# A change to a kernel

A Trainium2 kernel in raw Bass. Each change is traced through the code before it is run; then its result is given, and at the end why.

## The inputs

From the reference program:

~~~python
kernel_name = 'mk_conv_preact_d4_conv_nchw64_r2_b1ac08'
~~~

The reference program's inputs, by name, type and shape:

~~~text
x: float32 [32, 32, 56, 56]
L0_conv_W: float32 [56, 56]
L1_conv_spatial_weight: float32 [25]
L2_conv_w: float32 [1, 1, 3]
L3_conv_temperature: float32 [4, 1, 1]
L3_conv_w_qkv: float32 [160, 32]
L3_conv_w_dw3: float32 [160, 1, 3, 3]
L3_conv_w_dw5: float32 [160, 1, 5, 5]
L3_conv_w_dw7: float32 [160, 1, 7, 7]
L3_conv_w_fuse: float32 [160, 480]
L3_conv_b_fuse: float32 [160]
L3_conv_w_proj: float32 [32, 32]
~~~

## The kernel

This version passes the check below. Parts that the changes do not touch are left out, as marked.

~~~python
from contextlib import ExitStack
import numpy as np
import concourse.bass as bass
from concourse import mybir
B, C, H, W = 32, 32, 56, 56
N = H * W
P = 128
TB = P // C
T = B // TB
CS = C // 2
UB = P // CS
U = B // UB
R1 = 2
HP = H + 2 * R1
R3 = 3
WP = W + 2 * R3
XPN = WP * WP + 4
O = 5 * C
NG = 2 * 7
NF = 4
SEG = N // NF
TC = 112
NM = SEG // TC
EPS_GN = 1e-5
ARENA = 48400
# ... lines 26 to 51 left out
def size(piece):
    return piece[1] * piece[4] * piece[6]
# ... lines 54 to 69 left out
def packed_view(buf, at, piece, unit):
    _, nb, sb, _, ng, sg, w, _ = piece
    r = buf[:, at * unit:(at + size(piece)) * unit]
    if sg == 0:
        return r if sb == 0 else r.rearrange("p (b k) -> p b k", b=nb)
    if sb == 0:
        return r.rearrange("p (g k) -> p g k", g=ng)
    return r.rearrange("p (b g k) -> p b g k", b=nb, g=ng)
def placed(stages):
    out, at = [], 0
    for pieces in stages:
        rows, here = [], 0
        for piece in pieces:
            rows.append((piece, here))
            here += size(piece)
        out.append((at, rows, here))
        at += here
    return out, at
ROW_NET, ROW_PAIRS = placed(network(N))
IMG_NET, IMG_PAIRS = placed(network(H))
TMP = max(max(n for _, _, n in ROW_NET), W * max(n for _, _, n in IMG_NET))
HALF_TAPS = [(0, 1), (0, 2)] + [(dh, dw) for dh in (1, 2) for dw in range(-2, 3)]
def tap(dh, dw):
    return (dh + R1) * (2 * R1 + 1) + dw + R1
def program(nc, x, wdct_t, keep, ident_in, same_batch, same_head, shifts, sw, gate_w, temp,
            wqkv, dw3, dw5, dw7, fuse_t, bias_in, proj_t, out):
    f32, u8 = mybir.dt.float32, mybir.dt.uint8
    ALU, ACT, AX = mybir.AluOpType, mybir.ActivationFunctionType, mybir.AxisListType
    ctx = ExitStack()
    with ctx:
        img = nc.dram_tensor("img", (2, B, N), f32).ap()
        ydct = nc.dram_tensor("ydct", (B, 2, N), f32).ap()
        x3d = nc.dram_tensor("x3d", (B * C, N), f32).ap()
        xpad = nc.dram_tensor("xpad", (B * C, XPN), f32).ap()
        words = nc.dram_tensor("words", (5, B * C, N), f32).ap()
        prodd = nc.dram_tensor("prodd", (B * C, N), f32).ap()
        rd = nc.dram_tensor("rd", (B * C, N), f32).ap()
        row_masks = nc.dram_tensor("row_masks", (T, P, ROW_PAIRS), u8).ap()
        img_masks = nc.dram_tensor("img_masks", (U * 2, P, IMG_PAIRS * W), u8).ap()
# ... lines 109 to 112 left out
        prod_t = prodd.rearrange("(t p) n -> t p n", p=P)
        ydct_t = ydct.rearrange("(t b) c n -> t b c n", b=TB)
        xpad_u = xpad.rearrange("(u b c) n -> u b c n", b=UB, c=C)
        xpad_b = xpad.rearrange("(b c) n -> b c n", c=C)
# ... lines 117 to 119 left out
        out_u = out.rearrange("(u b c) n -> u b c n", b=UB, c=C)
        out_tb = out.rearrange("(t b c) n -> t b c n", b=TB, c=C)
        rd_tb = rd.rearrange("(t b c) n -> t b c n", b=TB, c=C)
        def sb(name, shape, dt=f32):
            return ctx.enter_context(nc.sbuf_tensor(name, shape, dt))
# ... lines 125 to 127 left out
        head1 = sb("head1", [P, P])
        convm = sb("convm", [P, P])
        wt = sb("wt", [P, NG, O])
        projm = sb("projm", [P, P])
        bias = sb("bias", [P, 2])
        tempc = sb("tempc", [P, 1])
        small = sb("small", [P, 64])
        stats = sb("stats", [P, 7, 6])
        psum = ctx.enter_context(nc.psum_tensor("psum", [P, 8, 512], f32))
        def take(state, cols):
            at = state[0]
            state[0] += cols
            assert state[0] <= ARENA, state
            return arena[:, at:at + cols]
        sems = {}
        def sem(name):
            if name not in sems:
                sems[name] = ctx.enter_context(nc.semaphore(name))
            return sems[name]
        round_done = sem("round_done")
        go = {n: sem("go_" + n) for n in ("pe", "act", "dve", "pool")}
        def end_round(eng, name):
            eng.drain().then_inc(round_done, 1)
            eng.wait_ge(go[name], 1)
            eng.sem_clear(go[name])
        def close_round(sp, used):
            sp.wait_ge(round_done, len(go))
            for s in used:
                sp.sem_clear(s)
            sp.sem_clear(round_done)
            for n in go:
                sp.sem_inc(go[n], 1)
        def newton(link, root, square, spare):
            link(nc.vector.tensor_tensor(spare, root, root, ALU.mult))
            link(nc.vector.scalar_tensor_tensor(out=spare, in0=spare, scalar=-0.5, in1=square,
                                                op0=ALU.mult, op1=ALU.mult))
            link(nc.vector.scalar_tensor_tensor(out=root, in0=spare, scalar=1.5, in1=root,
                                                op0=ALU.add, op1=ALU.mult))
        s_const, s_rows, s_imgw, s_img, s_ydct = (sem(n) for n in (
            "s_const", "s_rows", "s_imgw", "s_img", "s_ydct"))
# ... lines 168 to 183 left out
        NI = 2 * B
# ... lines 185 to 195 left out
        def setup_sync(sp):
# ... lines 197 to 207 left out
            for g, (c0, cn) in enumerate(parts):
                for j in range(4):
                    sp.dma_start(wqz[g][0:cn, j, C * j:C * j + C], wqkv[c0:c0 + cn, :]).then_inc(s_const, 16)
            for b in range(TB):
                sp.dma_start(projm[C * b:C * b + C, C * b:C * b + C], proj_t).then_inc(s_const, 16)
            for c in range(2):
# ... lines 214 to 224 left out
        def setup_vector(dve):
            done = [0]
            def link(ins):
                done[0] += 1
                ins.then_inc(s_chain, 1)
                dve.wait_ge(s_chain, done[0])
# ... lines 231 to 236 left out
            link(last)
            link(nc.vector.bn_aggr(small[0:NI, 0:2], stats[0:NI].rearrange("p a b -> p (a b)")))
            nc.vector.tensor_scalar_add(small[0:NI, 2:3], small[0:NI, 1:2], EPS_GN).then_inc(s_sq_in, 1)
            dve.wait_ge(s_sq_out, 1)
            link(nc.vector.reciprocal(small[0:NI, 4:5], small[0:NI, 3:4]))
            newton(link, small[0:NI, 4:5], small[0:NI, 2:3], small[0:NI, 5:6])
            nc.vector.tensor_scalar(rows2[0:NI, :], rows2[0:NI, :], small[0:NI, 0:1], small[0:NI, 4:5],
                                    ALU.subtract, ALU.mult).then_inc(s_norm, 1)
            dve.wait_ge(s_const, 16 * CONSTS)
            nc.vector.tensor_copy(masks[0:H, 0, 0:2 * 8 * W], keep_f[0:H])
            link(nc.vector.tensor_scalar_mul(swc, swc, 0.5))
            for k in range(25):
                nc.vector.tensor_scalar_mul(diag[:, k, :], ident[:, :], swc[:, k:k + 1])
            link(nc.vector.tensor_scalar_mul(convm[:, :], shf[:, 0, :], gwc[:, 0:1]))
            for j in (1, 2):
                link(nc.vector.scalar_tensor_tensor(out=convm[:, :], in0=shf[:, j, :], scalar=gwc[:, j:j + 1],
                                                    in1=convm[:, :], op0=ALU.mult, op1=ALU.add))
            for size_, col, j in ((7, 34, 2), (5, 9, 1), (3, 0, 0)):
                edge = (7 - size_) // 2
                for g, (_, cn) in enumerate(parts):
                    for ky in range(size_):
                        for kx in range(size_):
                            k = (ky + edge) * 7 + kx + edge
                            at = col + ky * size_ + kx
                            if size_ == 7:
                                last = nc.vector.tensor_scalar_mul(fs[g][0:cn, k, :], fz[g][0:cn, j, :],
                                                                   dws[g][0:cn, at:at + 1])
                            else:
                                last = nc.vector.scalar_tensor_tensor(
                                    out=fs[g][0:cn, k, :], in0=fz[g][0:cn, j, :], scalar=dws[g][0:cn, at:at + 1],
                                    in1=fs[g][0:cn, k, :], op0=ALU.mult, op1=ALU.add)
                if size_ == 3:
                    last.then_inc(s_taps, 1)
                else:
                    link(last)
            dve.wait_ge(s_dct1, 8)
# ... lines 273 to 279 left out
        def setup_scalar(act):
            act.wait_ge(s_sq_in, 1)
            nc.scalar.activation(small[0:NI, 3:4], small[0:NI, 2:3], ACT.Sqrt).then_inc(s_sq_out, 1)
            for i in range(8):
                act.wait_ge(s_dct1, i + 1)
                nc.scalar.activation(imgt[0:H, 8 * i:8 * i + 8, :],
                                     psum[0:H, i % 4, 0:448].rearrange("p (i j) -> p i j", j=W), ACT.Copy).then_inc(s_dct1c, 1)
            for g in range(NG):
                act.wait_ge(s_wmm, g + 1)
                nc.scalar.activation(wt[:, g, :], psum[:, g % 4, 0:O], ACT.Copy).then_inc(s_wcp, 1)
        def setup_tensor(pe):
            pe.wait_ge(s_const, 16 * CONSTS)
            pe.wait_ge(s_img, 32)
            for i in range(8):
                if i >= 4:
                    pe.wait_ge(s_dct1c, i - 3)
                for a in range(8):
                    last = nc.tensor.matmul(psum[0:H, i % 4, a * W:(a + 1) * W], imgs[0:H, 8 * i + a, :],
                                            wdct[0:H, :], start=True, stop=True)
                last.then_inc(s_dct1, 1)
            for i in range(8):
                pe.wait_ge(s_dct1c, i + 1)
                if i >= 4:
                    pe.wait_ge(s_dct2c, i - 3)
                for a in range(8):
                    last = nc.tensor.matmul(psum[0:H, 4 + i % 4, a * W:(a + 1) * W], imgt[0:H, 8 * i + a, :],
                                            wdct[0:H, :], start=True, stop=True)
                last.then_inc(s_dct2, 1)
            pe.wait_ge(s_taps, 1)
            for g in range(NG):
                if g >= 4:
                    pe.wait_ge(s_wcp, g - 3)
                mm = []
                for j in range(4):
                    dx = 4 * (g % 2) + j
                    if dx < 7:
                        for q, (_, cn) in enumerate(parts):
                            mm.append((wqz[q][0:cn, j, :], fs[q][0:cn, (g // 2) * 7 + dx, :]))
                for n, (a, b) in enumerate(mm):
                    last = nc.tensor.matmul(psum[:, g % 4, 0:O], a, b, start=(n == 0), stop=(n == len(mm) - 1))
                last.then_inc(s_wmm, 1)
        CONSTS = 11 + 2 * 6 + 8 + TB
        NWD = 5
        a_x, a_y, a_st3, a_stp = sem("a_x"), sem("a_y"), sem("a_st3"), sem("a_stp")
        a_ch, a_sqi, a_sqo, a_norm = sem("a_ch"), sem("a_sqi"), sem("a_sqo"), sem("a_norm")
        a_sq, a_n2, a_n2e, a_nrm, a_nt = sem("a_sq"), sem("a_n2"), sem("a_n2e"), sem("a_nrm"), sem("a_nt")
        a_wide, a_rt, a_rni, a_sp = sem("a_wide"), sem("a_rt"), sem("a_rni"), sem("a_sp")
        a_g0, a_q, a_pr, a_dot, a_s, a_g, a_acc, a_half = (sem(n) for n in (
            "a_g0", "a_q", "a_pr", "a_dot", "a_s", "a_g", "a_acc", "a_half"))
        a_yv, a_yc, a_e, a_x3, a_xp = sem("a_yv"), sem("a_yc"), sem("a_e"), sem("a_x3"), sem("a_xp")
        a_sems = [a_x, a_y, a_st3, a_stp, a_ch, a_sqi, a_sqo, a_norm, a_sq, a_n2, a_n2e, a_nrm, a_nt, a_wide, a_rt,
                  a_rni, a_sp, a_g0, a_q, a_pr, a_dot, a_s, a_g, a_acc, a_half, a_yv, a_yc, a_e, a_x3, a_xp]
        st = [a_free]
        xt = [take(st, N) for _ in range(2)]
        yt = take(st, N)
        xn = [take(st, HP * HP).rearrange("p (h w) -> p h w", w=HP) for _ in range(2)]
        rn = take(st, HP * HP).rearrange("p (h w) -> p h w", w=HP)
        EH = H // 2 + R1
        NH = len(HALF_TAPS)
        NT = 2 * NH
        w_at = st[0]
        prd = [take(st, EH * W) for _ in range(2)]
        qq = [take(st, EH * W) for _ in range(2)]
        ss = [take(st, (EH + R1) * HP).rearrange("p (h w) -> p h w", w=HP) for _ in range(2)]
        g_at = st[0]
        gg = [take(st, N // 2) for _ in range(4)]
        xp = take(st, XPN)
        g0 = take(st, N)
        NB = N // TC
        n2p = psum[0:TC, 7, 0:NB * TB]
        nr, nt, n2 = (take(st, NB * TB)[0:TC] for _ in range(3))
        spread = NB * TB * C
        wide = [arena[0:TC, at:at + spread].rearrange("p (k c) -> p k c", c=C) for at in (w_at, g_at)]
        xi = [v[:, R1:R1 + H, R1:R1 + W] for v in xn]
        rni = rn[:, R1:R1 + H, R1:R1 + W]
        xpi = xp[:, 0:WP * WP].rearrange("p (h w) -> p h w", w=WP)[:, R3:R3 + H, R3:R3 + W]
        A_INIT = sem("a_init")
        GATE_AT, NORM_AT = 4, 16
        END_SLOTS = 8
        def rect(v, r0, rows, dh, dw):
            return v[:, r0 + dh:r0 + dh + rows, R1 + dw:R1 + dw + W]
        def img3(v):
            return v.rearrange("p (h w) -> p h w", w=W)
        def a_sync(sp, end, start, k):
            if end is not None:
                sp.wait_ge(a_x3, 1)
                sp.dma_start(x3_t[end], xt[k]).then_inc(a_st3, 16)
                sp.wait_ge(a_xp, 1)
                sp.dma_start(xpad_t[end], xp).then_inc(a_stp, 16)
                sp.wait_ge(a_st3, 16)
            if start is not None:
                sp.dma_start(xt[k], x_t[start]).then_inc(a_x, 16)
                for b in range(TB):
                    sp.dma_start(yt[C * b:C * b + 2, :], ydct_t[start, b]).then_inc(a_y, 16)
                sp.wait_ge(a_x, 16)
                sp.wait_ge(a_y, 16 * TB)
            if end is not None:
                sp.wait_ge(a_stp, 16)
        def a_pool(pool):
            pool.wait_ge(a_rni, 7)
            for g in range(NT):
                dh, dw = HALF_TAPS[g % NH]
                r0 = (H // 2) * (g // NH)
                if g >= 2:
                    pool.wait_ge(a_s, g - 1)
                nc.gpsimd.tensor_tensor(img3(qq[g % 2]), rect(rn, r0, EH, 0, 0), rect(rn, r0, EH, dh, dw),
                                        ALU.mult).then_inc(a_q, 1)
        class Chain:
            def __init__(self, dve):
                self.dve, self.done, self.norms = dve, 0, 0
            def link(self, ins):
                self.done += 1
                ins.then_inc(a_ch, 1)
                self.dve.wait_ge(a_ch, self.done)
            def moments(self, x):
                for i in range(7):
                    last = nc.vector.bn_stats(stats[:, i, :], x[:, i * 448:(i + 1) * 448])
                self.link(last)
                self.link(nc.vector.bn_aggr(small[:, 0:2], stats[:, :, :].rearrange("p a b -> p (a b)")))
                nc.vector.tensor_scalar_add(small[:, 2:3], small[:, 1:2], EPS_GN).then_inc(a_sqi, 1)
            def normalise(self, dst, x):
                self.norms += 1
                self.dve.wait_ge(a_sqo, self.norms)
                self.link(nc.vector.reciprocal(small[:, 4:5], small[:, 3:4]))
                newton(self.link, small[:, 4:5], small[:, 2:3], small[:, 5:6])
                return nc.vector.tensor_scalar(dst, img3(x), small[:, 0:1], small[:, 4:5], ALU.subtract, ALU.mult)
        def a_end_vector(chain, k):
            dve, link, x = chain.dve, chain.link, xt[k]
            chain.moments(x)
            yield
            link(chain.normalise(xi[k], x))
            yield
            link(nc.vector.tensor_reduce(small[:, 10:11], xi[k], AX.XY, ALU.add))
            link(nc.vector.tensor_scalar(small[:, 11:12], small[:, 10:11], 0.0, 2.0 / N, ALU.is_ge, ALU.mult))
            nc.vector.tensor_scalar_add(small[:, 12:13], small[:, 11:12], -1.0 / N).then_inc(a_yv, 1)
            yield
            yield
            yield
            dve.wait_ge(a_e, 1)
            link(nc.vector.tensor_scalar_add(small[:, 14:15], small[:, 13:14], 1.0))
            link(nc.vector.reciprocal(small[:, 15:16], small[:, 14:15]))
            nc.vector.scalar_tensor_tensor(out=img3(x), in0=xi[k], scalar=small[:, 15:16], in1=img3(x),
                                           op0=ALU.mult, op1=ALU.add).then_inc(a_x3, 1)
            dve.wait_ge(a_x3, 1)
            yield
            chain.moments(x)
            yield
            chain.normalise(xpi, x).then_inc(a_xp, 1)
            yield
        def a_start_vector(chain, k):
            dve, link, x = chain.dve, chain.link, xt[k]
            for _ in range(3):
                yield
            dve.wait_ge(a_x, 16)
            dve.wait_ge(a_y, 16 * TB)
            link(nc.vector.tensor_tensor(x, x, yt, ALU.add))
            yield
            chain.moments(x)
            yield
            chain.normalise(xi[k], x).then_inc(a_norm, 1)
            for _ in range(6):
                yield
            dve.wait_ge(a_nrm, 1)
            link(nc.vector.tensor_scalar_max(nr, nr, 1e-18))
            link(nc.vector.reciprocal(nr, nr))
            newton(link, nr, n2, nt)
            link(nc.vector.tensor_tensor(nt, nr, nr, ALU.mult))
            nc.vector.scalar_tensor_tensor(out=nt, in0=nt, scalar=1e8, in1=n2, op0=ALU.min,
                                           op1=ALU.mult).then_inc(a_nt, 1)
            yield
        def a_vector(chain, k, beside):
            dve = chain.dve
            for i in range(7):
                dve.wait_ge(a_sp, i + 1)
                rows = slice(8 * i, 8 * i + 8)
                nc.vector.scalar_tensor_tensor(out=img3(g0)[:, rows, :],
                                               in0=psum[:, i, 0:448].rearrange("p (h w) -> p h w", w=W), scalar=1.0,
                                               in1=xi[k][:, rows, :], op0=ALU.add, op1=ALU.mult).then_inc(a_g0, 1)
            def products(g):
                dh, dw = HALF_TAPS[g % NH]
                r0 = (H // 2) * (g // NH)
                if g >= 2:
                    dve.wait_ge(a_dot, g - 1)
                nc.vector.tensor_tensor(img3(prd[g % 2]), rect(xn[k], r0, EH, 0, 0), rect(xn[k], r0, EH, dh, dw),
                                        ALU.mult).then_inc(a_pr, 1)
            products(0)
            for g in range(NT):
                dh, dw = HALF_TAPS[g % NH]
                r0 = (H // 2) * (g // NH)
                if g + 1 < NT:
                    products(g + 1)
                dve.wait_ge(a_dot, g + 1)
                dve.wait_ge(a_q, g + 1)
                if g >= 2:
                    dve.wait_ge(a_g, g - 1)
                s = ss[g % 2]
                for i in range(4):
                    rows = min(8, EH - 8 * i)
                    c = slice(448 * i, 448 * i + W * rows)
                    last = nc.vector.scalar_tensor_tensor(
                        out=s[:, 8 * i:8 * i + rows, R1:R1 + W], in0=img3(qq[g % 2][:, c]), scalar=1e8,
                        in1=psum[:, 4 + i, 0:W * rows].rearrange("p (h w) -> p h w", w=W), op0=ALU.min, op1=ALU.mult)
                last.then_inc(a_s, 1)
                dve.wait_ge(a_s, g + 1)
                if g >= 2:
                    dve.wait_ge(a_acc, g - 1)
                r = r0 + R1
                nc.vector.scalar_tensor_tensor(out=img3(gg[2 * (g % 2)]), in0=rect(s, R1, H // 2, 0, 0), scalar=1.0,
                                               in1=rect(xn[k], r, H // 2, dh, dw), op0=ALU.add, op1=ALU.mult)
                nc.vector.scalar_tensor_tensor(out=img3(gg[2 * (g % 2) + 1]), in0=rect(s, R1, H // 2, -dh, -dw),
                                               scalar=1.0, in1=rect(xn[k], r, H // 2, -dh, -dw),
                                               op0=ALU.add, op1=ALU.mult).then_inc(a_g, 1)
                next(beside, None)
                if g % NH == NH - 1:
                    dve.wait_ge(a_acc, g + 1)
                    for i in range(4):
                        at = (N // 2) * (g // NH) + 392 * i
                        last = nc.vector.tensor_tensor(xt[k][:, at:at + 392], xt[k][:, at:at + 392],
                                                       psum[:, i, 0:392], ALU.add)
                    last.then_inc(a_half, 1)
            for _ in beside:
                pass
        def a_spread_scalar(act):
            for v, out_ in ((nr, wide[0]), (nt, wide[1])):
                nc.scalar.activation(out_, v.unsqueeze(2).to_broadcast([TC, NB * TB, C]), ACT.Copy).then_inc(a_wide, 1)
            for i in range(7):
                act.wait_ge(a_rt, i + 1)
                nc.scalar.activation(rni[:, 8 * i:8 * i + 8, :],
                                     psum[:, i, 0:448].rearrange("p (h w) -> p h w", w=W), ACT.Copy).then_inc(a_rni, 1)
        def a_root_scalar(act, n):
            act.wait_ge(a_sqi, n)
            nc.scalar.activation(small[:, 3:4], small[:, 2:3], ACT.Sqrt).then_inc(a_sqo, 1)
        def a_end_scalar(act):
            a_root_scalar(act, 1)
            act.wait_ge(a_yc, 1)
            nc.scalar.activation(small[:, 13:14], psum[:, 7, 0:1], ACT.Exp, scale=-1.0).then_inc(a_e, 1)
            a_root_scalar(act, 2)
        def a_start_scalar(act, k, norms, taps):
            a_root_scalar(act, norms + 1)
            act.wait_ge(a_norm, 1)
            if taps:
                act.wait_ge(a_acc, NH + 1)
            nc.scalar.activation(img3(g0), xi[k], ACT.Square).then_inc(a_sq, 1)
            act.wait_ge(a_n2, 1)
            nc.scalar.activation(n2, n2p, ACT.Copy).then_inc(a_n2e, 1)
            act.wait_ge(a_n2e, 1)
            nc.scalar.activation(nr, n2, ACT.Sqrt).then_inc(a_nrm, 1)
        def a_gate_tensor(pe):
            pe.wait_ge(a_yv, 1)
            nc.tensor.matmul(psum[:, 7, 0:1], convm[:, :], small[:, 12:13], start=True, stop=True).then_inc(a_yc, 1)
            pe.wait_ge(a_e, 1)
        def a_norm_tensor(pe):
            pe.wait_ge(a_sq, 1)
            for k in range(NB):
                last = nc.tensor.matmul(n2p[:, TB * k:TB * k + TB], g0[:, TC * k:TC * k + TC], ones4[:, 0::C],
                                        start=True, stop=True)
            last.then_inc(a_n2, 1)
            pe.wait_ge(a_n2e, 1)
        def a_tensor(pe, ends, starts):
            for q, done_ in enumerate((a_rt, a_sp)):
                pe.wait_ge(a_wide, q + 1)
                for i in range(7):
                    if q:
                        pe.wait_ge(a_rni, i + 1)
                    for j in range(4):
                        at = TB * (4 * i + j)
                        last = nc.tensor.transpose(psum[:, i, TC * j:TC * j + TC],
                                                   wide[q][:, at:at + TB, :].rearrange("p b c -> p (b c)"),
                                                   ident[0:TC, 0:TC])
                    last.then_inc(done_, 1)
            def dots(g):
                pe.wait_ge(a_pr, g + 1)
                if g:
                    pe.wait_ge(a_s, g)
                for i in range(4):
                    n = W * min(8, EH - 8 * i)
                    last = nc.tensor.matmul(psum[:, 4 + i, 0:n], ones4, prd[g % 2][:, 448 * i:448 * i + n],
                                            start=True, stop=True)
                last.then_inc(a_dot, 1)
            pe.wait_ge(a_g0, 7)
            dots(0)
            for g in range(NT):
                dh, dw = HALF_TAPS[g % NH]
                if (ends and g == GATE_AT) or (starts and g == NORM_AT):
                    pe.wait_ge(a_s, g + 1)
                    if g == GATE_AT:
                        a_gate_tensor(pe)
                    else:
                        a_norm_tensor(pe)
                if g + 1 < NT:
                    dots(g + 1)
                if g == NH:
                    pe.wait_ge(a_half, 1)
                if g % NH == 0:
                    for i in range(4):
                        at = (N // 2) * (g // NH) + 392 * i
                        nc.tensor.matmul(psum[:, i, 0:392], diag[:, tap(0, 0), :], g0[:, at:at + 392],
                                         start=True, stop=False)
                pe.wait_ge(a_g, g + 1)
                for n, kk in enumerate((tap(dh, dw), tap(-dh, -dw))):
                    for i in range(4):
                        last = nc.tensor.matmul(psum[:, i, 0:392], diag[:, kk, :],
                                                gg[2 * (g % 2) + n][:, 392 * i:392 * i + 392],
                                                start=False, stop=(g % NH == NH - 1 and n == 1))
                last.then_inc(a_acc, 1)
        def a_init(dve):
            for v in (*xn, *ss):
                nc.vector.memset(v, 0.0)
            nc.vector.memset(rn, 1.0)
            nc.vector.memset(xp, 0.0)
            nc.vector.memset(yt, 1e-8).then_inc(A_INIT, 1)
            dve.wait_ge(A_INIT, 1)
        def a_round_scalar(act, k, ends, starts):
            a_spread_scalar(act)
            if ends:
                a_end_scalar(act)
            if starts:
                a_start_scalar(act, 1 - k, 2 if ends else 0, True)
            end_round(act, "act")
        def a_round_vector(dve, k, ends, starts):
            chain = Chain(dve)
            def beside():
                if ends:
                    yield from a_end_vector(chain, 1 - k)
                else:
                    for _ in range(END_SLOTS):
                        yield
                if starts:
                    yield from a_start_vector(chain, 1 - k)
            a_vector(chain, k, beside())
            end_round(dve, "dve")
        def a_round_tensor(pe, ends, starts):
            a_tensor(pe, ends, starts)
            end_round(pe, "pe")
        def a_round_pool(pool):
            a_pool(pool)
            end_round(pool, "pool")
# ... lines 617 to 624 left out
        SI = len(IMG_NET)
        def turned(v):
            return v.rearrange("p (h w) -> p w h", w=W)
        def b_load(sp, u, dst, loaded):
            for b in range(UB):
                sp.dma_start(dst[CS * b:CS * b + CS, :], xpad_u[u, b, 0:CS]).then_inc(loaded, 16)
        def b_begin(sp):
            b_load(sp, 0, bin_, b_in)
            b_load(sp, 0, bx, b_out)
        def b_sync(sp, u, beside, more=True):
            count = [0] * 4
            for d in range(2):
                for s, (at, _, n) in enumerate(IMG_NET):
# ... lines 638 to 643 left out
                    if q % 3 == 2:
                        next(beside, None)
                    if q == 5 and more:
                        sp.wait_ge(b_cp, 1)
                        sp.sem_clear(b_in)
# ... lines 649 to 659 left out
        def unpaired(rows, n):
# ... lines 661 to 668 left out
            for i in sorted(free):
                if runs and runs[-1][1] == i:
                    runs[-1][1] = i + 1
                else:
                    runs.append([i, i + 1])
            return runs
        def b_scalar(act, beside):
            act.wait_ge(b_in, 16 * UB)
            nc.scalar.activation(img3(bk[0]), bini, ACT.Copy).then_inc(b_cp, 1)
            for d in range(2):
# ... lines 679 to 682 left out
                for s, (_, rows, _) in enumerate(IMG_NET):
# ... lines 684 to 691 left out
                    if runs:
                        ins.then_inc(b_cp, 1)
                    else:
                        act.sem_inc(b_cp, 1)
                    if q % 3 == 2:
# ... lines 697 to 727 left out
        WORD_AT = [1, 2, 3, 4]
        CROWS = 8
        CCH = H // CROWS
        xpad_tb = xpad.rearrange("(t b c) n -> t b c n", b=TB, c=C)
        words_tb = words.rearrange("w (t b c) n -> w t b c n", b=TB, c=C)
        def c_sync(sp, t, bs):
            def load(b):
                for j in range(4):
                    sp.dma_start(cx[b % 2][C * j:C * j + C, :],
                                 xpad_tb[t, bs[b], :, j:j + WP * WP]).then_inc(c_in[b % 2], 16)
# ... lines 738 to 750 left out
        def c_tensor(pe, images):
            n = 0
            for b in range(images):
                pe.wait_ge(c_in[b % 2], 64 * (b // 2 + 1))
                xv = cx[b % 2].rearrange("p (h w) -> p h w", w=WP)
                for r in range(CCH):
                    for m, (o0, on) in enumerate(parts):
                        if n >= 2:
                            pe.wait_ge(c_ev, n - 1)
                        for g in range(NG):
                            y0, x0 = CROWS * r + g // 2, 4 * (g % 2)
                            last = nc.tensor.matmul(psum[0:on, n % 2, 0:CROWS * W], wt[:, g, o0:o0 + on],
                                                    xv[:, y0:y0 + CROWS, x0:x0 + W], start=(g == 0), stop=(g == NG - 1))
                        last.then_inc(c_mm, 1)
                        n += 1
        def c_scalar(act, images):
            n = 0
            for b in range(images):
                for r in range(CCH):
                    for m, (o0, on) in enumerate(parts):
                        act.wait_ge(c_mm, n + 1)
                        if b >= 2 and r == 0 and m == 0:
                            act.wait_ge(c_st[b % 2], 80)
                        nc.scalar.activation(co[b % 2][m][0:on, 448 * r:448 * r + 448], psum[0:on, n % 2, 0:448],
                                             ACT.Identity, bias=bias[0:on, m:m + 1]).then_inc(c_ev, 1)
                        n += 1
                        yield
# ... lines 778 to 788 left out
        DUOS = ((1, 3), (3, 5))
        SR = len(ROW_NET)
        def together(piece):
            return piece[2] == 0 or piece[5] == 0 or piece[6] == 1
        def duo_views(piece, w0, w1):
            base, nb, sb_, j0, ng, sg, w, d = piece
            ws = slice(w0, w1)
            if sg == 0 and sb_ == 0:
                lo = base + j0
                return dall[:, ws, lo:lo + w], dall[:, ws, lo + d:lo + d + w]
# ... lines 799 to 805 left out
        def duo_packed(at, piece, w0, w1):
            _, nb, sb_, _, ng, sg, w, _ = piece
            v = dtmps[:, w0:w1, at:at + size(piece)]
            if sg == 0:
                return v if sb_ == 0 else v.rearrange("p w (b k) -> p w b k", b=nb)
            if sb_ == 0:
                return v.rearrange("p w (g k) -> p w g k", g=ng)
            return v.rearrange("p w (b g) -> p w b g", b=nb)
        def duo_mask(mask, at, piece, w0, w1):
            _, nb, sb_, _, ng, sg, w, _ = piece
            v = mask[:, at:at + size(piece)]
            if sg == 0:
                v = v if sb_ == 0 else v.rearrange("p (b k) -> p b k", b=nb)
            elif sb_ == 0:
                v = v.rearrange("p (g k) -> p g k", g=ng)
            else:
                v = v.rearrange("p (b g) -> p b g", b=nb)
            return v.unsqueeze(1).to_broadcast([P, w1 - w0, *v.shape[1:]])
        def parts_of(rows, w0, w1):
            for piece, at in rows:
                if w1 - w0 > 1 and together(piece):
                    yield (*duo_views(piece, w0, w1), lambda m, q=piece, a=at: duo_mask(m, a, q, w0, w1),
                           duo_packed(at, piece, w0, w1))
                else:
                    for w in range(w0, w1):
                        yield (*pair_views(dall[:, w, :], piece, 1), lambda m, q=piece, a=at: packed_view(m, a, q, 1),
                               packed_view(dtmps[:, w, :], at, piece, 1))
        LOTS = ((0, 1), *DUOS)
        STEPS = range(-2, SR)
        def d_load(sp, t, lot):
            for w in range(*LOTS[lot]):
                sp.dma_start(dw_[w], words_t[w, t]).then_inc(d_ld[w], 16)
        def d_store(sp, t, lot):
            sp.wait_ge(d_hi[lot], SR)
            for w in range(*LOTS[lot]):
                sp.dma_start(words_t[w, t], dw_[w]).then_inc(d_st[lot], 16)
        def d_begin(sp):
            d_load(sp, 0, 0)
            d_load(sp, 0, 1)
            sp.sem_inc(d_st[2], 32)
        def d_sync(sp, t, beside, slots=1, more=True):
            sp.wait_ge(d_st[2], 32)
            sp.sem_clear(d_st[2])
# ... lines 849 to 874 left out
        def d_lots(s):
            return [(k, s + 2 - k) for k in range(3) if 0 <= s + 2 - k < SR]
# ... lines 877 to 934 left out
        E_BESIDE = 4
        E_LOAD = 6
        E_SQ, E_ROOT, E_RECIP, E_SCALE, E_PE, E_TR, E_MM, E_SEG = 4, 1, 2, 4, 3, NM, 4, 8
        E_HALF = E_SQ + E_ROOT + E_RECIP + E_SCALE + E_PE + E_TR + E_MM + NF * E_SEG
        E_OUT = 16
        E_SLOTS = 2 * len(ROW_NET)
        E_NAMES = ("qk", "v", "ssq", "rt", "rn", "sc", "tr", "trc", "a", "am", "ex", "p", "pt", "ptc", "o", "oc",
# ... lines 942 to 953 left out
        def segment(v, boxed, f):
            return v[:, f * SEG:(f + 1) * SEG] if boxed else v.rearrange("p (n f) -> p f n", f=NF)[:, f, :]
        def e_sync(sp, ts):
            def load(k, a):
                for i in range(2):
                    sp.dma_start(eqk[i], words_t[1 + 2 * a + i, ts[k]]).then_inc(es[k]["qk"], 16)
# ... lines 960 to 983 left out
        def idle(slots):
            for _ in range(slots):
                yield
        def e_scalar(act, tiles):
            for k in range(tiles):
# ... lines 989 to 992 left out
                for a in range(2):
# ... lines 994 to 1025 left out
                    for f in range(NF):
                        n = NF * a + f
                        yield
                        act.wait_ge(e["am"], n + 1)
                        nc.scalar.activation(eam[n % 2], eam[n % 2], ACT.Exp, scale=tempc[:, 0:1]).then_inc(e["ex"], 1)
                        yield from idle(E_SEG - 3)
                        act.wait_ge(e["pt"], n + 1)
# ... lines 1033 to 1042 left out
        def e_vector(dve, tiles):
            for k in range(tiles):
                e = es[k]
                done = [0]
                def link(ins):
                    done[0] += 1
                    ins.then_inc(e["ch"], 1)
                    dve.wait_ge(e["ch"], done[0])
                yield from idle(E_LOAD)
                for a in range(2):
# ... lines 1053 to 1059 left out
                    for f in range(NF):
# ... lines 1061 to 1074 left out
                        link(nc.vector.reciprocal(small[:, 50:51], small[:, 49:50]))
                        nc.vector.tensor_scalar_mul(w, w, small[:, 50:51]).then_inc(e["p"], 1)
                        yield from idle(E_SEG - 2)
                yield from idle(E_OUT)
                dve.wait_ge(e["oc"], 8)
                for n in range(8):
                    dve.wait_ge(e["o"], 9 + n)
                    part = segment(eo1, False, n // 2)[:, 392 * (n % 2):392 * (n % 2) + 392]
                    nc.vector.tensor_tensor(part, psum[:, 6 + n % 2, 0:392], part, ALU.mult).then_inc(e["oc"], 1)
                    yield from idle(E_OUT // 8)
                yield from idle(E_SLOTS - E_LOAD - 2 * E_HALF - 2 * E_OUT)
# ... lines 1086 to 1103 left out
                    def scores(f):
                        n = NF * a + f
                        if n >= 2:
                            pe.wait_ge(e["am"], n - 1)
                        for m in range(NM):
                            last = nc.tensor.matmul(psum[:, 2 + n % 2, :], eqt[0][0:TC, f * NM + m, :],
                                                    kt[0:TC, :, m, :], start=(m == 0), stop=(m == NM - 1))
                        last.then_inc(e["a"], 1)
# ... lines 1112 to 1146 left out
        def undoing(net, unit, where):
            return [(where, at * unit, n * unit) for at, _, n in reversed(net)]
        def load_mask(sp, order, w, q):
            where, at, n = order[q]
            sp.dma_start(fm[w][q % 4][:, 0:n], where[w][:, at:at + n]).then_inc(f_mld[w][q % 4], 16)
        def back_masks(sp, order, beside=iter(())):
            next(beside, None)
            for q in range(len(order)):
                for w in range(2):
                    if q >= 4:
                        sp.wait_ge(f_hi[w], q - 3)
                        load_mask(sp, order, w, q)
                        for _ in range(E_BESIDE // 2):
                            next(beside, None)
                yield
            for _ in beside:
                pass
        def renew_masks(sp, w, stages, order):
            sp.wait_ge(f_hi[w], stages)
            for ld in f_mld[w]:
                sp.sem_clear(ld)
            if order:
                for q in range(4):
                    load_mask(sp, order, w, q)
# ... lines 1171 to 1212 left out
        def f_order(r):
            return undoing(ROW_NET, 1, [row_masks_t2[r, 0], row_masks_t2[r, 1]])
        def f_begin(sp):
            for w in range(2):
                sp.dma_start(fw[w], prod_t2[0, w]).then_inc(f_ld[w], 16)
                for q in range(4):
                    load_mask(sp, f_order(0), w, q)
                sp.sem_inc(f_st[w], 16 * 2 * TB)
        def f_sync(sp, r, beside, more=True):
            for q, _ in enumerate(back_masks(sp, f_order(r), beside)):
                if q == SR // 2:
                    for i in range(2):
                        sp.wait_ge(f_st[i], 16 * 2 * TB)
                        sp.sem_clear(f_st[i])
                    for w in range(2):
# ... lines 1228 to 1230 left out
            for w in range(2):
                renew_masks(sp, w, SR, f_order(r + 1) if more else g_order(0))
            for w in range(2):
                sp.wait_ge(f_ev, 7 * (w + 1))
                if more:
                    sp.sem_clear(f_ld[w])
                    sp.dma_start(fw[w], prod_t2[r + 1, w]).then_inc(f_ld[w], 16)
                for b in range(TB):
                    sp.dma_start(rd_t2[r, w, b, 0:CS], fr[w][C * b:C * b + CS, :]).then_inc(f_st[0], 16)
                sp.wait_ge(f_add, 7 * (w + 1))
                for b in range(TB):
                    sp.dma_start(out_t2[r, w, b, CS:C], fx[w][C * b + CS:C * b + C, :]).then_inc(f_st[1], 16)
            if not more:
                for i in range(2):
                    sp.wait_ge(f_st[i], 16 * 2 * TB)
                    sp.sem_clear(f_st[i])
        prod_t2 = prodd.rearrange("(r w p) n -> r w p n", w=2, p=P)
        x3_t2 = x3d.rearrange("(r w p) n -> r w p n", w=2, p=P)
        row_masks_t2 = row_masks.rearrange("(r w) p n -> r w p n", w=2)
        rd_t2 = rd.rearrange("(r w b c) n -> r w b c n", w=2, b=TB, c=C)
        out_t2 = out.rearrange("(r w b c) n -> r w b c n", w=2, b=TB, c=C)
        def f_scalar(act, beside):
            back_scalar(act, ROW_NET, 1, fw, ftmp, lambda a, w: a.wait_ge(f_ld[w], 16), beside=beside)
            act.wait_ge(f_x, 32)
            for n in range(14):
                w, i = n // 7, n % 7
                act.wait_ge(f_mm, n + 1)
                nc.scalar.activation(fr[w][:, 448 * i:448 * i + 448], psum[:, n % 8, 0:448], ACT.Copy).then_inc(f_ev, 1)
        def f_vector(dve, beside):
            back_vector(dve, ROW_NET, 1, fw, ftmp, beside=beside)
            dve.wait_ge(f_x, 32)
            for n in range(14):
                w, i = n // 7, n % 7
                dve.wait_ge(f_ev, n + 1)
                c = slice(448 * i, 448 * i + 448)
                nc.vector.tensor_tensor(fx[w][:, c], fx[w][:, c], fr[w][:, c], ALU.add).then_inc(f_add, 1)
        def f_tensor(pe):
            for n in range(14):
                w, i = n // 7, n % 7
                if i == 0:
                    pe.wait_ge(f_hi[w], SR)
                if n >= 8:
                    pe.wait_ge(f_ev, n - 7)
                nc.tensor.matmul(psum[:, n % 8, 0:448], projm[:, :], fw[w][:, 448 * i:448 * i + 448],
                                 start=True, stop=True).then_inc(f_mm, 1)
        g_ld = [sem("g_ld0"), sem("g_ld1")]
        st = [0]
# ... lines 1278 to 1286 left out
        def g_load(sp, r):
            for w in range(2):
                for b in range(UB):
                    sp.dma_start(gin[w][CS * b:CS * b + CS, :], rd_r[r, w, b, 0:CS]).then_inc(g_ld[w], 16)
        def g_order(r):
            return [x for d in (1, 0) for x in undoing(IMG_NET, W, [img_masks_r[r, 0, d], img_masks_r[r, 1, d]])]
        def g_sync(sp, r, more):
            for q, _ in enumerate(back_masks(sp, g_order(r))):
                if q == 4:
                    for w in range(2):
                        for b in range(UB):
                            sp.dma_start(gx[w][CS * b:CS * b + CS, :], x3_r[r, w, b, 0:CS]).then_inc(f_x, 16)
                if q == 8 and more:
                    for w in range(2):
                        sp.wait_ge(f_turn, w + 1)
                        sp.sem_clear(g_ld[w])
                    g_load(sp, r + 1)
            for w in range(2):
                renew_masks(sp, w, 2 * SI, g_order(r + 1) if more else None)
            for w in range(2):
                sp.wait_ge(f_add, w + 1)
# ... lines 1308 to 1312 left out
        def g_scalar(act):
            for w in range(2):
                act.wait_ge(g_ld[w], 16 * UB)
                nc.scalar.activation(img3(gw[0][w]), turned(gin[w]), ACT.Copy).then_inc(f_turn, 1)
            back_scalar(act, IMG_NET, W, gw[0], gtmp, lambda a, w: a.wait_ge(f_turn, w + 1))
            for w in range(2):
                act.wait_ge(f_hi[w], SI)
                nc.scalar.activation(img3(gw[1][w]), turned(gw[0][w]), ACT.Copy).then_inc(f_turn, 1)
            back_scalar(act, IMG_NET, W, gw[1], gtmp, lambda a, w: a.wait_ge(f_turn, w + 3), q0=SI)
        def g_vector(dve):
            back_vector(dve, IMG_NET, W, gw[0], gtmp)
            back_vector(dve, IMG_NET, W, gw[1], gtmp, q0=SI)
            dve.wait_ge(f_x, 16 * 2 * UB)
            for w in range(2):
                dve.wait_ge(f_hi[w], 2 * SI)
                nc.vector.tensor_tensor(gx[w], gx[w], gw[1][w], ALU.add).then_inc(f_add, 1)
        block = ctx.enter_context(nc.Block())
        FR, GR = T // 2, U // 2
        @block.sync
        def _(sp):
# ... lines 1333 to 1355 left out
            with sp.Fori(0, T - 1) as t:
                d_sync(sp, t, c_sync(sp, t + 1, range(TB)))
                close_round(sp, c_sems + d_sems)
            d_sync(sp, T - 1, e_sync(sp, (0, 1)), slots=E_BESIDE, more=False)
# ... lines 1360 to 1366 left out
            with sp.Fori(0, GR - 1) as r:
                g_sync(sp, r, True)
                close_round(sp, f_sems)
            g_sync(sp, GR - 1, False)
# ... lines 1371 to 1390 left out
        def _(act):
# ... lines 1392 to 1395 left out
            end_round(act, "act")
            a_round_scalar(act, 0, False, True)
            with act.Fori(0, (T - 2) // 2):
                for k in (1, 0):
                    a_round_scalar(act, k, True, True)
            a_round_scalar(act, (T - 1) % 2, True, False)
            a_end_scalar(act)
            end_round(act, "act")
# ... lines 1404 to 1410 left out
            with act.Fori(0, T - 1):
                d_scalar(act, c_scalar(act, TB))
                end_round(act, "act")
            d_scalar(act, e_scalar(act, 2), slots=E_BESIDE)
# ... lines 1415 to 1424 left out
        def _(dve):
# ... lines 1426 to 1428 left out
            end_round(dve, "dve")
            for _ in a_start_vector(Chain(dve), 0):
                pass
            end_round(dve, "dve")
            a_round_vector(dve, 0, False, True)
            with dve.Fori(0, (T - 2) // 2):
                for k in (1, 0):
                    a_round_vector(dve, k, True, True)
            a_round_vector(dve, (T - 1) % 2, True, False)
            for _ in a_end_vector(Chain(dve), (T - 1) % 2):
                pass
            end_round(dve, "dve")
            with dve.Fori(0, U):
                b_vector(dve)
                end_round(dve, "dve")
            with dve.Fori(0, T - 1):
                d_vector(dve)
                end_round(dve, "dve")
            d_vector(dve, e_vector(dve, 2))
            end_round(dve, "dve")
            with dve.Fori(0, FR - 1):
                f_vector(dve, e_vector(dve, 2))
                end_round(dve, "dve")
            f_vector(dve, iter(()))
            end_round(dve, "dve")
            with dve.Fori(0, GR):
                g_vector(dve)
                end_round(dve, "dve")
        @block.tensor
        def _(pe):
            setup_tensor(pe)
            end_round(pe, "pe")
            end_round(pe, "pe")
            a_norm_tensor(pe)
            end_round(pe, "pe")
            a_round_tensor(pe, False, True)
            with pe.Fori(0, (T - 2) // 2):
                for k in range(2):
                    a_round_tensor(pe, True, True)
            a_round_tensor(pe, True, False)
            a_gate_tensor(pe)
            end_round(pe, "pe")
            end_round(pe, "pe")
            with pe.Fori(1, U - 1):
                c_tensor(pe, 1)
                end_round(pe, "pe")
            c_tensor(pe, 2)
            end_round(pe, "pe")
            with pe.Fori(0, T - 1):
                c_tensor(pe, TB)
                end_round(pe, "pe")
            e_tensor(pe, 2)
            end_round(pe, "pe")
            with pe.Fori(0, FR - 1):
                e_tensor(pe, 2)
                f_tensor(pe)
                end_round(pe, "pe")
            f_tensor(pe)
            end_round(pe, "pe")
            with pe.Fori(0, GR):
                end_round(pe, "pe")
def kernel(**inputs):
    import concourse.bacc as _bacc
    from concourse.bass_utils import run_bass_kernel_spmd as _run
    f = {k: np.asarray(v) for k, v in inputs.items()}
    rows = np.arange(P)
    xs = np.bitwise_xor(np.arange(H), 2).astype(np.float64)
# ... lines 1496 to 1499 left out
    arrays = {
# ... lines 1501 to 1509 left out
        "temp": np.tile(np.repeat(f["L3_conv_temperature"].reshape(4), 8), TB).reshape(P, 1),
# ... lines 1511 to 1520 left out
    for name, a in arrays.items():
        a = np.ascontiguousarray(a)
        given[f"in_{name}"] = a
        args.append(nc.dram_tensor(f"in_{name}", a.shape, mybir.dt.from_np(a.dtype), kind="ExternalInput").ap())
    args.append(nc.dram_tensor("out_0", (B * C, N), mybir.dt.float32, kind="ExternalOutput").ap())
# ... lines 1526 to 1529 left out
~~~

## The check

Each version is built for the chip and then run in the instruction-level simulator with its race detector on. The run must end, and the outputs must be finite and agree with the reference within bounds. A version can fail by a data race, a semaphore race, a deadlock, NaN or inf, wrong values, a read of memory that it has not written, or a refusal by the build. The simulator fills memory that was never written with NaN and refuses most reads of bytes that still belong to an earlier tile. The race detector takes semaphore waits and drains, with what follows from them, as order. Queue order serves between TensorE's matmuls and transposes, except in the row-tile case below; on another engine it does not order a compute instruction's write after an earlier compute instruction's read, whatever the distance. It also counts as data races, when nothing orders them, two engines on one PSUM bank and 32-partition quadrant, reads included; two matmuls from different row tiles of one tiling mode into one bank and quadrant; and two Pool instructions in which different Q7 cores both read or both write the same 16 partitions, the cores being counted from each operand's start partition. A wait on an engine's compute instruction covers its earlier compute instructions. Most reads of SBUF or PSUM bytes last written under another tensor's name are refused, padding included.

## Change 1, to the kernel above

~~~diff
--- before.py
+++ after.py
@@ -346,7 +346,8 @@
         xp = take(st, XPN)
         g0 = take(st, N)
         NB = N // TC
-        n2p = psum[0:TC, 7, 0:NB * TB]
+        n2p = psum[0:TC, 7, 512 - NB * TB:512]
+        gatep = psum[:, 7, 512 - NB * TB - 1:512 - NB * TB]
         nr, nt, n2 = (take(st, NB * TB)[0:TC] for _ in range(3))
         spread = NB * TB * C
         wide = [arena[0:TC, at:at + spread].rearrange("p (k c) -> p k c", c=C) for at in (w_at, g_at)]
@@ -437,7 +438,7 @@
             chain.moments(x)
             yield
             chain.normalise(xi[k], x).then_inc(a_norm, 1)
-            for _ in range(6):
+            for _ in range(7):
                 yield
             dve.wait_ge(a_nrm, 1)
             link(nc.vector.tensor_scalar_max(nr, nr, 1e-18))
@@ -462,6 +463,13 @@
                     dve.wait_ge(a_dot, g - 1)
                 nc.vector.tensor_tensor(img3(prd[g % 2]), rect(xn[k], r0, EH, 0, 0), rect(xn[k], r0, EH, dh, dw),
                                         ALU.mult).then_inc(a_pr, 1)
+            def read_half(h):
+                dve.wait_ge(a_acc, NH * (h + 1))
+                for i in range(4):
+                    at = (N // 2) * h + 392 * i
+                    last = nc.vector.tensor_tensor(xt[k][:, at:at + 392], xt[k][:, at:at + 392],
+                                                   psum[:, i, 0:392], ALU.add)
+                last.then_inc(a_half, 1)
             products(0)
             for g in range(NT):
                 dh, dw = HALF_TAPS[g % NH]
@@ -486,17 +494,13 @@
                 r = r0 + R1
                 nc.vector.scalar_tensor_tensor(out=img3(gg[2 * (g % 2)]), in0=rect(s, R1, H // 2, 0, 0), scalar=1.0,
                                                in1=rect(xn[k], r, H // 2, dh, dw), op0=ALU.add, op1=ALU.mult)
+                if g == NH:
+                    read_half(0)
                 nc.vector.scalar_tensor_tensor(out=img3(gg[2 * (g % 2) + 1]), in0=rect(s, R1, H // 2, -dh, -dw),
                                                scalar=1.0, in1=rect(xn[k], r, H // 2, -dh, -dw),
                                                op0=ALU.add, op1=ALU.mult).then_inc(a_g, 1)
                 next(beside, None)
-                if g % NH == NH - 1:
-                    dve.wait_ge(a_acc, g + 1)
-                    for i in range(4):
-                        at = (N // 2) * (g // NH) + 392 * i
-                        last = nc.vector.tensor_tensor(xt[k][:, at:at + 392], xt[k][:, at:at + 392],
-                                                       psum[:, i, 0:392], ALU.add)
-                    last.then_inc(a_half, 1)
+            read_half(1)
             for _ in beside:
                 pass
         def a_spread_scalar(act):
@@ -512,7 +516,7 @@
         def a_end_scalar(act):
             a_root_scalar(act, 1)
             act.wait_ge(a_yc, 1)
-            nc.scalar.activation(small[:, 13:14], psum[:, 7, 0:1], ACT.Exp, scale=-1.0).then_inc(a_e, 1)
+            nc.scalar.activation(small[:, 13:14], gatep, ACT.Exp, scale=-1.0).then_inc(a_e, 1)
             a_root_scalar(act, 2)
         def a_start_scalar(act, k, norms, taps):
             a_root_scalar(act, norms + 1)
@@ -520,21 +524,22 @@
             if taps:
                 act.wait_ge(a_acc, NH + 1)
             nc.scalar.activation(img3(g0), xi[k], ACT.Square).then_inc(a_sq, 1)
-            act.wait_ge(a_n2, 1)
+            act.wait_ge(a_n2, 4)
             nc.scalar.activation(n2, n2p, ACT.Copy).then_inc(a_n2e, 1)
             act.wait_ge(a_n2e, 1)
             nc.scalar.activation(nr, n2, ACT.Sqrt).then_inc(a_nrm, 1)
         def a_gate_tensor(pe):
             pe.wait_ge(a_yv, 1)
-            nc.tensor.matmul(psum[:, 7, 0:1], convm[:, :], small[:, 12:13], start=True, stop=True).then_inc(a_yc, 1)
+            nc.tensor.matmul(gatep, convm[:, :], small[:, 12:13], start=True, stop=True).then_inc(a_yc, 1)
             pe.wait_ge(a_e, 1)
-        def a_norm_tensor(pe):
+        def a_norm_tensor(pe, part):
             pe.wait_ge(a_sq, 1)
-            for k in range(NB):
+            for k in range(NB * part // 4, NB * (part + 1) // 4):
                 last = nc.tensor.matmul(n2p[:, TB * k:TB * k + TB], g0[:, TC * k:TC * k + TC], ones4[:, 0::C],
                                         start=True, stop=True)
             last.then_inc(a_n2, 1)
-            pe.wait_ge(a_n2e, 1)
+            if part == 3:
+                pe.wait_ge(a_n2e, 1)
         def a_tensor(pe, ends, starts):
             for q, done_ in enumerate((a_rt, a_sp)):
                 pe.wait_ge(a_wide, q + 1)
@@ -560,12 +565,12 @@
             dots(0)
             for g in range(NT):
                 dh, dw = HALF_TAPS[g % NH]
-                if (ends and g == GATE_AT) or (starts and g == NORM_AT):
+                if ends and g == GATE_AT:
                     pe.wait_ge(a_s, g + 1)
-                    if g == GATE_AT:
-                        a_gate_tensor(pe)
-                    else:
-                        a_norm_tensor(pe)
+                    a_gate_tensor(pe)
+                if starts and 0 <= g - NORM_AT < 4:
+                    pe.wait_ge(a_s, g + 1)
+                    a_norm_tensor(pe, g - NORM_AT)
                 if g + 1 < NT:
                     dots(g + 1)
                 if g == NH:
@@ -1459,7 +1464,8 @@
             setup_tensor(pe)
             end_round(pe, "pe")
             end_round(pe, "pe")
-            a_norm_tensor(pe)
+            for part in range(4):
+                a_norm_tensor(pe, part)
             end_round(pe, "pe")
             a_round_tensor(pe, False, True)
             with pe.Fori(0, (T - 2) // 2):
~~~

### Trace

**1. The hunks.**
- `n2p` moves within bank 7 from columns 0:112 to `512 - NB * TB:512`. A new name `gatep` is the column just before it.
- `a_start_vector` idles 7 yields after `a_norm` instead of 6.
- A new `read_half(h)` waits `a_acc`, adds psum banks 0-3 into `xt[k]` and increments `a_half`.
- `read_half(0)` runs in the middle of trip g == NH, between the two `gg` writes. `read_half(1)` runs after the loop. The old block at the end of trips 11 and 23 is gone.
- ACT's Exp reads `gatep`. ACT waits `a_n2` for 4 instead of 1.
- The gate matmul writes `gatep`. `a_norm_tensor` takes `part`, does a quarter of the matmuls, and waits `a_n2e` only in part 3.
- `a_tensor` calls the parts at g = 16, 17, 18, 19. The prologue calls all four.

**2. Numbers.** N = 3136, TC = 112, NB = 28, TB = 4, so NB*TB = 112. `n2p` is `psum[0:112, 7, 400:512]` and `gatep` is `psum[:, 7, 399:400]`. EH = 30. `dots` writes bank 4+i with n = 56*min(8, 30-8i), giving 448, 448, 448, 336, so bank 7 takes columns 0:336. `HALF_TAPS` has 2 + 10 = 12 entries, so NH = 12 and NT = 24. Parts cover k = 0..6, 7..13, 14..20, 21..27, which is all 28. Part 3 ends at column 400 + 112 = 512, inside the 2 KiB bank. The operands are fp32 matmul outputs in one bank, and ACT may read PSUM.

**3. Do later `dots` destroy the partial `n2p`?** Part 0 at g = 16 is followed by `dots(17)`, part 1 by `dots(18)`, part 2 by `dots(19)`, each with `start=True` into bank 7. The data columns 0:336 and 400:512 are disjoint. The Trainium skill, on PSUM, says that `first_mm` clears written bits over the bank and not the data, which stays readable. Every `n2p` matmul is a complete group (`start=True, stop=True`), so no sum is open when the bits are cleared. `setup_tensor` likewise puts eight complete groups into one bank and reads all 448 columns at once. The values survive to ACT's read.

**4. Bank 7 against DVE.** DVE reads bank 7 in trip g, then increments `a_s` to g+1. PE at g = 16 does `pe.wait_ge(a_s, g + 1)`, 17, before part 0. DVE's next read of bank 7 is in trip 17 behind `dve.wait_ge(a_dot, g + 1)`, 18, which is the last matmul of `dots(17)`, issued after part 0. The skill states that matmuls complete in program order. Trips 17, 18 and 19 have the same form with a_s 18, 19, 20. No overlap.

**5. Bank 7 against ACT.** ACT reads `n2p` after `act.wait_ge(a_n2, 4)`. The fourth increment comes only from part 3, after a_s 20, so DVE's read in trip 19 is over. PE then waits `a_n2e` before `dots(20)`, and DVE's next read needs a_dot 21. Could PE write the bank during ACT's read? Parts 0-2 precede the fourth increment and part 3 ends with the wait, so it cannot. The gate at g = 4 waits a_s 5, writes column 399, and PE waits `a_e` before `dots(5)`. ACT's Exp is enclosed the same way.

**6. Count of `a_n2`.** A normal start round makes 4 increments. The prologue loop `for part in range(4)` also makes 4, and part 3 waits `a_n2e`. The last round has starts False and no waiter. `a_n2` is in `a_sems`. `a_sq` is only waited at 1 four times, which does not consume it. The call of ACT's prologue is in left-out lines; its function body is printed and consistent with four.

**7. `g0` during the longer norm.** ACT writes `g0` with Square after `a_acc` >= 13, so PE's last diagonal read at g = 12 has finished. Parts 0-3 read `g0` behind `a_sq`. No other write of `g0` happens before the next round, which lies behind the drain and `round_done`.

**8. Slots of `beside`.** End segments take trips 0..7 (eight yields; without ends, END_SLOTS is 8). Start: trips 8, 9, 10 are empty, 11 adds `yt`, 12 is moments, 13 is normalise with `a_norm` and yield 1 of 7, 14..19 are yields 2..7, and 20 waits `a_nrm`. Can DVE at trip 20 block PE? To have reached it, DVE passed a_dot 21, hence part 3 and `a_n2e` are done, and ACT needs only its own Sqrt. PE at g = 16 needs `a_sq`: ACT needs `a_norm` (trip 13) and a_acc 13 (PE g = 12), both earlier. The a_nrm work completes before g = 21, and the remaining trips exhaust the generator.

**9. `read_half(0)`, deadlock.** DVE trip 12: `products(13)` waits a_dot 12, then a_dot 13 is waited. `dots(12)` is issued by PE in g = 11 and needs a_pr 13 and a_s 12, both given in trip 11. Then a_s becomes 13, a_acc 11 is waited, the first `gg` is written, and a_acc 12 is waited. PE reaches a_acc 12 after `pe.wait_ge(a_g, g + 1)`, 12, incremented in trip 11. PE at g = 12 runs `dots(13)` (a_pr 14, a_s 13, both earlier in DVE's order), then waits a_half 1. DVE gives it without needing anything further from PE. Then PE waits a_g 13, from the second `gg` write. No cycle.

**10. `read_half(0)`, data.** Banks 0-3 are complete at a_acc 12. PE's next write there is the `tap(0, 0)` matmul of g = 12, behind a_half 1. `dots(13)` may run beside the read, but it writes banks 4-7. ACT's reads of banks 0-6 ended with `a_rni`, and PE waited for all seven before the second transposes. Is `xt[k]` touched by another party? `beside` and SP use `xt[1 - k]`, and the taps read `xn[k]`. Half 0 writes columns 0:1568 and half 1 writes 1568:3136, once each.

**11. What the removed wait covered.** The old block ended trip 11 with a_acc 12. Trip 12 now starts without it. `prd[1]` is guarded by a_dot 12. `ss[0]`, read on DVE in trip 10, is guarded by `dve.wait_ge(a_g, g - 1)`, 11, whose increment sits on the later `gg` write. `gg[0]` and `gg[1]`, read by PE at g = 10, are guarded by a_acc 11. Pool's `qq` uses `a_s`. Trip 13 reuses `gg[2]`, `gg[3]` behind a_acc 12. Nothing depended on the removed wait.

**12. Last half.** `read_half(1)` waits a_acc 24, made at PE g = 23 after a_g 24. PE touches banks 0-3 no more in the round. `a_half` reaches 2, as before, and only 1 is waited.

**13. Weighing.** No fault was found in the ordering, counts, banks or values. The riskiest access is `n2p` held in bank 7 across three `dots` calls while DVE reads that bank. It is closed by the disjoint columns, by `pe.wait_ge(a_s, g + 1)` before each part, and by `pe.wait_ge(a_n2e, 1)` after the last. The forecast is a pass.

Verdict before the run: it passes the check (chance of passing: 95 in 100).

### Result

The version passed the check.

## Why change 1 passed

A near version failed with a data race:

~~~text
PsumBankConflict: PSUM bank conflict (core 0): DVE READ(psum) and the earlier PE WRITE(psum) both use PSUM bank 7, partitions 0-31, and nothing orders them: the earlier instruction is PE instruction #525 and engine DVE is only synchronized with PE instructions through #518.
Prior Instruction I-17330 :  PE Matmult out=[dt.float32@psum_set+4008:[[4096, 112], [1, 4]]] in=[dt.float32@arena_set+3200:[[48400, 128], [32, 4]], dt.float32@arena_set+44888:[[48400, 128], [1, 112]]] start_tensor_calc=True stop_tensor_calc=True tile_size=(128, 128) tile_position=(0, 0)  update:S[a_n2]++1
[cut]
~~~

From that version to this one:

~~~diff
--- before.py
+++ after.py
@@ -439,5 +439,5 @@
             yield
             chain.normalise(xi[k], x).then_inc(a_norm, 1)
-            for _ in range(6):
+            for _ in range(7):
                 yield
             dve.wait_ge(a_nrm, 1)
@@ -532,4 +532,5 @@
             pe.wait_ge(a_yv, 1)
             nc.tensor.matmul(gatep, convm[:, :], small[:, 12:13], start=True, stop=True).then_inc(a_yc, 1)
+            pe.wait_ge(a_e, 1)
         def a_norm_tensor(pe, part):
             pe.wait_ge(a_sq, 1)
@@ -538,4 +539,6 @@
                                         start=True, stop=True)
             last.then_inc(a_n2, 1)
+            if part == 3:
+                pe.wait_ge(a_n2e, 1)
         def a_tensor(pe, ends, starts):
             for q, done_ in enumerate((a_rt, a_sp)):
@@ -563,10 +566,12 @@
             for g in range(NT):
                 dh, dw = HALF_TAPS[g % NH]
+                if ends and g == GATE_AT:
+                    pe.wait_ge(a_s, g + 1)
+                    a_gate_tensor(pe)
+                if starts and 0 <= g - NORM_AT < 4:
+                    pe.wait_ge(a_s, g + 1)
+                    a_norm_tensor(pe, g - NORM_AT)
                 if g + 1 < NT:
                     dots(g + 1)
-                if ends and g == GATE_AT:
-                    a_gate_tensor(pe)
-                if starts and 0 <= g - NORM_AT < 4:
-                    a_norm_tensor(pe, g - NORM_AT)
                 if g == NH:
                     pe.wait_ge(a_half, 1)
~~~

The easiest place to break is bank 7. DVE reads columns 0:336 of it in every trip, while the norm's four parts and the gate write columns 399:512. Separate columns do not protect the bank: the PSUM page of the Trainium skill and the check both treat two engines on one bank and quadrant as a conflict.

Here each part stands before `dots(g + 1)` and behind `pe.wait_ge(a_s, g + 1)`. The wait ends DVE's read of trip g. DVE's next read needs `a_dot` g+2, incremented by the last matmul of `dots(g + 1)`. The skill says matmuls complete in program order, so that wait covers the part.

The near version issued the part after `dots(g + 1)`. Its message shows this: PE #525 is seven instructions past #518, the last that DVE had synchronized with. Seven is the length of one part. The write at offset 4008 is 7*512 + 424, column 424, which is k = 6, the last matmul of part 0. #518 is then likely the last matmul of `dots(17)`.

The restored waits on `a_e` and `a_n2e` hold PE off the bank during ACT's reads. What their absence alone would do was not run.

On a chip. No chip run of this version is shown, and a pass in the simulator leaves that open.

The trace in hindsight. The forecast was right. Step 4 decided it, with step 5 for ACT: `a_s` g+1 before each part and `a_dot` g+2 after it enclose the write.

Step 10 has one false clause: "PE waited for all seven before the second transposes". The code is `pe.wait_ge(a_rni, i + 1)`, so bank i's second transposes wait for only i + 1, and all seven are reached only at the last bank. The conclusion about `read_half(0)` stands, since PE passes `a_rni` 7 long before trip 12.

Step 6 leaned on left-out lines for ACT's prologue call; the pass settles that count. The yields of step 8 and the semaphore values of steps 9 and 11 recount correctly.

To carry over. When a matmul group is put into a PSUM bank and quadrant that another engine reads each trip, check that it is issued after the wait for the last read and before the matmul whose increment releases the next read, or that the next read waits for the group itself; separate columns do not help.
